# A change to a kernel

A Trainium2 kernel in raw Bass. Each change is traced through the code before it is run; then its result is given, and at the end why.

## The inputs

From the reference program:

~~~python
kernel_name = 'mk_dlrm_tower_d1_rec_r8_a25f33'
~~~

The reference program's inputs, by name, type and shape:

~~~text
dense_ctx: float32 [512, 16]
ids: int32 [512, 32]
tbl_0: float32 [125000, 64]
tbl_1: float32 [125000, 64]
tbl_2: float32 [125000, 64]
tbl_3: float32 [1250, 64]
tbl_4: float32 [1000, 64]
tbl_5: float32 [12500, 64]
tbl_6: float32 [12500, 64]
tbl_7: float32 [12500, 64]
tbl_8: float32 [1250, 64]
tbl_9: float32 [1250, 64]
tbl_10: float32 [1000, 64]
tbl_11: float32 [1250, 64]
tbl_12: float32 [1250, 64]
tbl_13: float32 [1000, 64]
tbl_14: float32 [1250, 64]
tbl_15: float32 [1250, 64]
tbl_16: float32 [1000, 64]
tbl_17: float32 [1250, 64]
tbl_18: float32 [1250, 64]
tbl_19: float32 [1000, 64]
tbl_20: float32 [1250, 64]
tbl_21: float32 [1250, 64]
tbl_22: float32 [1250, 64]
tbl_23: float32 [1250, 64]
tbl_24: float32 [1250, 64]
tbl_25: float32 [12500, 64]
tbl_26: float32 [1250, 64]
tbl_27: float32 [12500, 64]
tbl_28: float32 [12500, 64]
tbl_29: float32 [1250, 64]
tbl_30: float32 [12500, 64]
tbl_31: float32 [1250, 64]
W_top1: float32 [272, 512]
b_top1: float32 [512]
W_top2: float32 [512, 256]
b_top2: float32 [256]
W_top3: float32 [256, 1]
L0_rec_W0: float32 [128, 1024]
L0_rec_b0: float32 [128]
L0_rec_W1: float32 [128, 4096]
L0_rec_b1: float32 [128]
~~~

## The kernel

This version passes the check below.

~~~python
import concourse.bass as bass
from concourse import mybir
from contextlib import ExitStack
import numpy as np
B = 512
M = 32
D = 64
O = 128
HALF = M // 2
SHIFTS = 4
LAST = 4
PAIRS = SHIFTS * HALF + LAST
GRAM = HALF // 2
COLS = PAIRS + GRAM + 1
VCOLS = PAIRS + 1
UNIT = 32
SUB = UNIT // 2
GROUP = 8
UNITS = 4
CHUNK = UNIT * UNITS
CHUNKS = B // CHUNK
PER_GATHER = 128 // M
TILES = UNIT // PER_GATHER
TOP1, TOP2 = 512, 256
DENSE = 16
BANK = 512
W1_PARTS = (0, 2, 8, 16, 24, 32)
def build(nc, table, ids, base, w1t, w0p, w0x, w0g, cin_b, top1, top1d, top2, top3, b_top, dense, out):
    F32, I32 = mybir.dt.float32, mybir.dt.int32
    ALU, ACT = mybir.AluOpType, mybir.ActivationFunctionType
    with ExitStack() as ctx:
        def sb(name, cols, dt=F32):
            return ctx.enter_context(nc.sbuf_tensor(name, [128, cols], dt))
        def sem(name):
            return ctx.enter_context(nc.semaphore(name))
        def at(t, col, dims, part=0, parts=128):
            row = t[:, :].ap[0][0]
            return bass.AP(t[:, :].tensor, part * row + col, [[row, parts]] + dims)
        t_sb = sb("t_sb", 2 * COLS * CHUNK)
        coef = sb("coef", VCOLS * O)
        coef_t_at = COLS * CHUNK
        rows = sb("rows", UNITS * TILES * D)
        prod = [sb(f"prod{n}", SUB * 2 * COLS) for n in range(4)]
        xbd = [sb(f"xbd{n}", UNIT * 2 * M) for n in range(2)]
        xx = [sb(f"xx{n}", UNIT * 2 * HALF) for n in range(2)]
        w1_sb = sb("w1_sb", M * O)
        w0p_sb = sb("w0p_sb", 4 * VCOLS)
        w0x_sb = sb("w0x_sb", 2 * 2 * HALF * HALF)
        w0g_sb = w0x_sb
        ident = sb("ident", 128)
        cin_bias = sb("cin_bias", 4)
        top_bias = sb("top_bias", 6)
        top3_sb = sb("top3_sb", 2)
        idx = sb("idx", UNITS * CHUNKS * TILES, I32)
        cross = coef
        pair_in, cross_in, base_in = 0, 2 * 4 * VCOLS, 2 * 4 * VCOLS + 4 * HALF * HALF
        ids_in = base_in + idx.shape[1]
        top1_at, top1d_at = 0, 2 * TOP1
        top2_at = top1d_at + 128
        dense_at = top2_at + 4 * TOP2
        z_at = dense_at + B
        hid1, hid2 = prod[0:2], prod[2]
        psum = ctx.enter_context(nc.psum_tensor("psum", [128, 8 * BANK], F32))
        def bank(n, col=0, cols=BANK, part=0, parts=128):
            return psum[part:part + parts, n * BANK + col:n * BANK + col + cols]
        XT = 0
        SPARE = 1
        TG = 2
        ACC = 6
        L3 = TG + 2
        L1 = XT
        C_BANKS = (ACC, ACC + 1, SPARE, TG)
        W_BANKS = (ACC, ACC + 1, SPARE)
        ids_in_sb = sem("ids_in_sb")
        w0p_in_sb, w0x_in_sb = sem("w0p_in_sb"), sem("w0x_in_sb")
        w1_in_sb = [sem(f"w1_in_sb{n}") for n in range(len(W1_PARTS) - 1)]
        small_in_sb = sem("small_in_sb")
        top_in_sb = sem("top_in_sb")
        w0g_in_sb = sem("w0g_in_sb")
        idx_ready = sem("idx_ready")
        ident_zero, ident_ready = sem("ident_zero"), sem("ident_ready")
        gathered = [sem(f"gathered{s}") for s in range(UNITS)]
        xt_done = sem("xt_done")
        xx_ready = sem("xx_ready")
        xbd_ready = sem("xbd_ready")
        prod_ready = sem("prod_ready")
        fills_ready = sem("fills_ready")
        w0_ready = sem("w0_ready")
        bias_ready = sem("bias_ready")
        t_done = sem("t_done")
        t_copied = [sem(f"t_copied{p}") for p in range(2)]
        cin1_done = sem("cin1_done")
        t_free = sem("t_free")
        u_done = sem("u_done")
        u_pairs = sem("u_pairs")
        u_cross = sem("u_cross")
        fold_step = sem("fold_step")
        pool_step = sem("pool_step")
        coef_tr = sem("coef_tr")
        coef_ready = [sem(f"coef_ready{n}") for n in range(2)]
        acc_free = sem("acc_free")
        l1_done, l1_ready = sem("l1_done"), sem("l1_ready")
        l2_done, l2_ready = sem("l2_done"), sem("l2_ready")
        l3_done, l3_ready = sem("l3_done"), sem("l3_ready")
        stored = sem("stored")
        W_PARTS = [(14, 16, 17, 19), (19, 21, 23, 25), (25, 27, 29, 32)]
        TOP_DMAS = 3 + 2 * TOP1 // 128
        W_ROWS = 8
        V_GROUPS = -(-VCOLS // 4)
        COPIER = [n % 3 // 2 for n in range(V_GROUPS)]
        DVE_SHIFTS, POOL_SHIFTS = range(0, 5), range(5, 8)
        FOLD_AT = 6 * TILES + 2
        def wait(eng, s, n):
            if not isinstance(n, int) or n > 0:
                eng.wait_ge(s, n)
        block = ctx.enter_context(nc.Block())
        @block.sync
        def _(sp):
            sp.dma_start(at(t_sb, ids_in, [[1, idx.shape[1]]]).bitcast(I32), ids).then_inc(ids_in_sb, 16)
            for n, (x0, x1) in enumerate(zip(W1_PARTS, W1_PARTS[1:])):
                sp.dma_start(w1_sb[:, x0 * O:x1 * O], w1t[:, x0 * O:x1 * O]).then_inc(w1_in_sb[n], 16)
            sp.dma_start(cin_bias[:, 0:2], cin_b).then_inc(small_in_sb, 16)
            sp.dma_start(top_bias[:, :], b_top).then_inc(small_in_sb, 16)
            sp.wait_ge(u_done, 2 * M)
            sp.dma_start(w0g_sb[:, :], w0g).then_inc(w0g_in_sb, 16)
            sp.dma_start(w1_sb[:, top1_at:top1_at + 2 * TOP1], top1).then_inc(top_in_sb, 16)
            sp.dma_start(w1_sb[:, top2_at:top2_at + 4 * TOP2], top2).then_inc(top_in_sb, 16)
            sp.dma_start(top3_sb[:, :], top3).then_inc(top_in_sb, 16)
            for j in range(TOP1 // 128):
                sp.dma_start(w1_sb[32 * j:32 * j + DENSE, top1d_at:top1d_at + 128], top1d[:, 128 * j:128 * (j + 1)])\
                    .then_inc(top_in_sb, 16)
                sp.dma_start(w1_sb[32 * j:32 * j + DENSE, dense_at:dense_at + B], dense).then_inc(top_in_sb, 16)
            sp.wait_ge(l3_ready, 2)
            row = prod[3][:, :].ap[0][0]
            sp.dma_start(out, bass.AP(prod[3][:, :].tensor, 0, [[32 * row, 4], [1, B // 4]])).then_inc(stored, 16)
            sp.wait_ge(stored, 16)
        def transpose_rows(pe, q, s):
            u = UNITS * q + s
            pe.wait_ge(gathered[s], (q + 1) * 16 * TILES)
            wait(pe, xx_ready, 2 * u)
            wait(pe, xbd_ready, 2 * u)
            for t in range(TILES // 2):
                c = (s * TILES + 2 * t) * D
                last = pe.matmul(bank(XT, 128 * t, 128), rows[:, c:c + 2 * D], ident[:, :],
                                 is_transpose=True, start=True, stop=True)
            last.then_inc(xt_done, 1)
        def copy_xx(act, q, s, g, ks):
            for k in ks:
                src = at(psum, XT * BANK + HALF * k, [[M, SUB], [0, 2], [1, HALF]], D * g, D)
                dst = at(xx[s % 2], g * SUB * 2 * HALF, [[2 * HALF, SUB], [HALF, 2], [1, HALF]], D * k, D)
                last = act.activation(dst, src, ACT.Copy)
            if k == 1:
                last.then_inc(xx_ready, 1)
        def copy_xbd(act, q, s, g, ks):
            for k in ks:
                src = at(psum, XT * BANK, [[M, SUB], [1, M]], D * g, D)
                dst = at(xbd[s % 2], g * SUB * 2 * M + M * k, [[2 * M, SUB], [1, M]], D * k, D)
                last = act.activation(dst, src, ACT.Copy)
            if k == 1:
                last.then_inc(xbd_ready, 1)
        def t_group(pe, q, s, v):
            u = UNITS * q + s
            g = v // 2
            if v % 2 == 0:
                pe.wait_ge(xbd_ready, 2 * u + g + 1)
                pe.wait_ge(prod_ready, 2 * u + g + 1)
            for p in range(2):
                wait(pe, t_copied[p], 4 * u + v - 1)
            for n in range(GROUP // 2):
                for p in range(2):
                    b = (v % 2) * GROUP + p * GROUP // 2 + n
                    last = pe.matmul(bank(TG + 2 * (v % 2) + n // 2, (n % 2) * 2 * COLS, 2 * COLS, D * p, D),
                                     xbd[s % 2][:, (g * SUB + b) * 2 * M:(g * SUB + b + 1) * 2 * M],
                                     prod[2 * (s % 2) + g][:, 2 * b * COLS:2 * (b + 1) * COLS],
                                     start=True, stop=True)
            last.then_inc(t_done, 1)
        def copy_t(eng, copy, p, q, t_at, s, v):
            u = UNITS * q + s
            if s == 0 and v == 0:
                wait(eng, t_free, q)
            eng.wait_ge(t_done, 4 * u + v + 1)
            for e in range(2):
                src = at(psum, (TG + 2 * (v % 2)) * BANK + e * COLS, [[BANK, 2], [2 * COLS, 2], [1, COLS]], D * p, D)
                c = s * UNIT + v * GROUP + p * GROUP // 2
                dst = t_sb[D * e:D * (e + 1), bass.ds(t_at + c, 1)]
                dst = bass.AP(dst.tensor, dst.offset, [list(dst.ap[0]), [2, 2], [1, 2], [CHUNK, COLS]])
                last = copy(dst, src)
            last.then_inc(t_copied[p], 1)
        def act_copy_t(act, q, t_at, s, v, p=0):
            copy_t(act, lambda o, i: act.activation(o, i, ACT.Copy), p, q, t_at, s, v)
        def dve_copy_t(dve, q, t_at, s, v):
            copy_t(dve, dve.tensor_copy, 1, q, t_at, s, v)
        def act_xx(act, q, s, g, ks=(0, 1)):
            u = UNITS * q + s
            act.wait_ge(xt_done, u + 1)
            wait(act, prod_ready, 2 * (u - 2) + g + 1)
            copy_xx(act, q, s, g, ks)
        def act_xbd(act, q, s, g, ks=(0, 1)):
            u = UNITS * q + s
            act.wait_ge(xt_done, u + 1)
            wait(act, t_done, 4 * (u - 2) + 2 * (g + 1))
            copy_xbd(act, q, s, g, ks)
        def products(dve, q, s, g, part=None):
            u = UNITS * q + s
            p, x, x0 = prod[2 * (s % 2) + g], xx[s % 2], g * SUB * 2 * HALF
            row, xrow = 2 * COLS, 2 * HALF
            if part in (None, 0):
                dve.wait_ge(xx_ready, 2 * u + g + 1)
                wait(dve, t_done, 4 * (u - 2) + 2 * (g + 1))
            for e in range(2):
                if part in (None, e):
                    dve.tensor_tensor(at(p, e * COLS, [[row, SUB], [HALF, SHIFTS], [1, HALF]]),
                                      at(x, x0, [[xrow, SUB], [0, SHIFTS], [1, HALF]]),
                                      at(x, x0 + SHIFTS * e, [[xrow, SUB], [1, SHIFTS], [1, HALF]]), ALU.mult)
            if part in (None, 2):
                dve.tensor_tensor(at(p, SHIFTS * HALF, [[row, SUB], [COLS, 2], [1, LAST]]),
                                  at(x, x0, [[xrow, SUB], [LAST, 2], [1, LAST]]),
                                  at(x, x0 + HALF // 2, [[xrow, SUB], [LAST, 2], [1, LAST]]), ALU.mult)
                dve.tensor_copy(at(p, PAIRS, [[row, SUB], [COLS, 2], [1, GRAM]]),
                                at(x, x0, [[xrow, SUB], [GRAM, 2], [1, GRAM]])).then_inc(prod_ready, 1)
        def weight_products(pe, x):
            if x in W1_PARTS:
                pe.wait_ge(w1_in_sb[W1_PARTS.index(x)], 16)
            k, y = divmod(x, HALF)
            w = w1_sb[:, x * O:(x + 1) * O]
            if x == 0:
                pe.wait_ge(w0_ready, 1)
            wait(pe, u_cross, x - 1)
            pe.matmul(bank(W_BANKS[2 * x % 3], 0, 4 * VCOLS), w, w0p_sb[:, :], start=True, stop=True)\
                .then_inc(u_done, 1)
            c = (2 * k * HALF + y) * HALF
            if x == 0:
                pe.wait_ge(w0_ready, 2)
            wait(pe, u_pairs, x)
            pe.matmul(bank(W_BANKS[(2 * x + 1) % 3], 0, HALF * HALF), w, w0x_sb[:, c:c + HALF * HALF],
                      start=True, stop=True).then_inc(u_done, 1)
        def copy_pairs(act, x):
            act.wait_ge(u_done, 2 * x + 1)
            src = at(psum, W_BANKS[2 * x % 3] * BANK, [[VCOLS, 4], [1, VCOLS]])
            act.activation(at(t_sb, coef_t_at + x, [[M, 4], [128, VCOLS]]), src, ACT.Copy).then_inc(u_pairs, 1)
        def copy_cross(dve, x):
            dve.wait_ge(u_done, 2 * x + 2)
            dve.tensor_copy(cross[:, x * HALF * HALF:(x + 1) * HALF * HALF],
                            bank(W_BANKS[(2 * x + 1) % 3], 0, HALF * HALF)).then_inc(u_cross, 1)
        XS, KS = HALF * HALF, HALF ** 3
        def add_cross(eng, e, i, k, dims, src, src_dims):
            dst = coef_t_at + i * 128 + 2 * M * e + HALF + HALF * k
            return eng.tensor_tensor(at(t_sb, dst, dims), at(t_sb, dst, dims), at(cross, src, src_dims), ALU.add)
        def fold_first(eng, shifts, step):
            for e in range(2):
                mine = [s for s in shifts if s // SHIFTS == e]
                for k in range(2 if mine else 0):
                    last = add_cross(eng, e, mine[0] % SHIFTS * HALF, k,
                                     [[HALF * 128, len(mine)], [128, HALF], [1, HALF]],
                                     k * KS + mine[0] * HALF, [[HALF, len(mine)], [XS, HALF], [1, HALF]])
            for e in range(2 if 0 in shifts else 0):
                last = add_cross(eng, e, SHIFTS * HALF, 0, [[HALF, 2], [128, LAST], [1, HALF]],
                                 LAST * e * XS + HALF // 2 * HALF, [[KS, 2], [XS, LAST], [1, HALF]])
            last.then_inc(step, 1)
        def fold_second(eng, shifts, step):
            for s in shifts:
                e, i = divmod(s, SHIFTS)
                for h, n in ((0, HALF - s), (HALF - s, s)) if s else ():
                    last = add_cross(eng, e, i * HALF + h, 0, [[HALF, 2], [128, n], [1, HALF]],
                                     (h + s) % HALF * XS + (HALF - s) * HALF, [[KS, 2], [XS, n], [1, HALF]])
            for e in range(2 if 0 in shifts else 0):
                last = add_cross(eng, e, SHIFTS * HALF, 0, [[HALF, 2], [128, LAST], [1, HALF]],
                                 (HALF // 2 + LAST * e) * XS + HALF // 2 * HALF, [[KS, 2], [XS, LAST], [1, HALF]])
            last.then_inc(step, 1)
        def transpose_coef(pe, n):
            if n == 0:
                pe.wait_ge(fold_step, 2)
            if n == HALF // 4:
                pe.wait_ge(fold_step, 3)
                pe.wait_ge(pool_step, 2)
            if n >= 4:
                pe.wait_ge(coef_ready[COPIER[n - 4]], COPIER[:n - 3].count(COPIER[n - 4]))
            for i in range(4 * n, min(4 * n + 4, VCOLS)):
                c = coef_t_at + i * 128
                last = pe.matmul(bank(C_BANKS[n % 4], (i - 4 * n) * 128, 128), t_sb[:, c:c + 128],
                                 ident[:, :], is_transpose=True, start=True, stop=True)
            last.then_inc(coef_tr if n < V_GROUPS - 1 else t_free, 1)
        def copy_coef(eng, copy, n):
            if n == COPIER.index(COPIER[n]):
                eng.wait_ge(fold_step, 3)
                eng.wait_ge(pool_step, 2)
            c = min(4, VCOLS - 4 * n) * O
            if n < V_GROUPS - 1:
                eng.wait_ge(coef_tr, n + 1)
            else:
                eng.wait_ge(t_free, 1)
            copy(coef[:, 4 * n * O:4 * n * O + c], bank(C_BANKS[n % 4], 0, c)).then_inc(coef_ready[COPIER[n]], 1)
        CIN = [(ACC + 1, w0g_sb, i * O, (PAIRS + i) * CHUNK, i == 0, i == GRAM - 1) for i in range(GRAM)]
        CIN += [(ACC, coef, i * O, (i if i < PAIRS else COLS - 1) * CHUNK, i == 0, i == VCOLS - 1) for i in range(VCOLS)]
        def cin(pe, c, t_at, part):
            if part == 0:
                for p in range(2):
                    pe.wait_ge(t_copied[p], (c + 1) * UNITS * 4)
                wait(pe, acc_free, 2 * c)
            for n, w, wc, tc, first, end in CIN[len(CIN) * part // 4:len(CIN) * (part + 1) // 4]:
                last = pe.matmul(bank(n, 0, CHUNK), w[:, wc:wc + O], t_sb[:, bass.ds(t_at + tc, CHUNK)],
                                 start=first, stop=end)
                if end:
                    last.then_inc(cin1_done if n == ACC + 1 else t_free, 1)
        def copy_z(act, q):
            for n, done in ((1, cin1_done), (0, t_free)):
                act.wait_ge(done, q + 2 - n)
                act.activation(w1_sb[:, bass.ds(z_at + (1 - n) * B + q * CHUNK, CHUNK)], bank(ACC + n, 0, CHUNK),
                               ACT.Identity, bias=cin_bias[:, 3 - n:4 - n]).then_inc(acc_free, 1)
        def chunk(step, q, far, final=False):
            for s in range(UNITS):
                ahead = (q, s + far) if s + far < UNITS else (None if final else (q + 1, s + far - UNITS))
                step(q, s, ahead)
        @block.gpsimd
        def _(pool):
            pool.memset(ident[:, :], 0.0).then_inc(ident_zero, 1)
            pool.wait_ge(ident_zero, 1)
            pool.affine_select(out=ident[:, :], in_=ident[:, :], compare_op=ALU.not_equal, fill=1.0, base=0,
                               pattern=[[-1, 128]], channel_multiplier=1).then_inc(ident_ready, 1)
            pool.wait_ge(idx_ready, 1)
            for u in range(CHUNKS * UNITS):
                s = u % UNITS
                if u >= UNITS:
                    pool.wait_ge(xt_done, u - UNITS + 1)
                for n in range(TILES):
                    c = (s * TILES + n) * D
                    g = u * TILES + n
                    if g == FOLD_AT:
                        pool.wait_ge(u_pairs, M)
                        pool.wait_ge(u_cross, M)
                        fold_first(pool, POOL_SHIFTS, pool_step)
                        pool.wait_ge(pool_step, 1)
                        fold_second(pool, POOL_SHIFTS, pool_step)
                    pool.indirect_dma_start(rows[:, c:c + D], None, table[:, :],
                                            bass.IndirectOffsetOnAxis(ap=idx[:, g:g + 1], axis=0))\
                        .then_inc(gathered[s], 16)
        @block.tensor
        def _(pe):
            pe.wait_ge(ident_ready, 1)
            def weights(start, end):
                for x in range(start, end):
                    weight_products(pe, x)
            weights(0, W_ROWS)
            transpose_rows(pe, 0, 0)
            weights(W_ROWS, W_PARTS[0][0])
            transpose_rows(pe, 0, 1)
            pe.wait_ge(fills_ready, 1)
            for s, (x0, x1, x2, x3) in enumerate(W_PARTS):
                t_group(pe, 0, s, 0)
                t_group(pe, 0, s, 1)
                weights(x0, x1)
                t_group(pe, 0, s, 2)
                weights(x1, x2)
                t_group(pe, 0, s, 3)
                weights(x2, x3)
                transpose_rows(pe, (s + 2) // UNITS, (s + 2) % UNITS)
            for v in range(4):
                t_group(pe, 0, 3, v)
            pe.wait_ge(u_pairs, M)
            pe.wait_ge(u_cross, M)
            for p in range(2):
                pe.wait_ge(t_copied[p], UNITS * 4)
            for n in range(V_GROUPS):
                transpose_coef(pe, n)
                if n == V_GROUPS // 2:
                    transpose_rows(pe, 1, 1)
            for n in range(2):
                pe.wait_ge(coef_ready[n], COPIER.count(n))
            pe.wait_ge(w0g_in_sb, 16)
            def step(q, s, ahead, last_at):
                for v in range(4):
                    t_group(pe, q, s, v)
                if ahead:
                    transpose_rows(pe, *ahead)
                cin(pe, q - 1, last_at, s)
            with pe.Fori(1, CHUNKS - 1) as q:
                t_last = pe.snap((q + 1) % 2 * (COLS * CHUNK))
                chunk(lambda q, s, ahead: step(q, s, ahead, t_last), q, 2)
            c = CHUNKS - 1
            chunk(lambda q, s, ahead: step(q, s, ahead, (c - 1) % 2 * COLS * CHUNK), c, 2, final=True)
            pe.wait_ge(top_in_sb, TOP_DMAS * 16)
            pe.wait_ge(xx_ready, 2 * CHUNKS * UNITS)
            pe.wait_ge(xbd_ready, 2 * CHUNKS * UNITS)
            for p in range(2):
                pe.wait_ge(t_copied[p], CHUNKS * UNITS * 4 - 1)
            for j in range(TOP1 // 128):
                pe.matmul(bank(L1 + j), w1_sb[32 * j:32 * j + DENSE, top1d_at:top1d_at + 128],
                          w1_sb[32 * j:32 * j + DENSE, dense_at:dense_at + B], start=True, stop=False)
            for part in range(4):
                cin(pe, c, c % 2 * COLS * CHUNK, part)
            for n in range(2):
                pe.wait_ge(acc_free, 2 * CHUNKS - 1 + n)
                for j in range(TOP1 // 128):
                    c = top1_at + n * TOP1 + 128 * j
                    last = pe.matmul(bank(L1 + j), w1_sb[:, c:c + 128], w1_sb[:, z_at + n * B:z_at + (n + 1) * B],
                                     start=False, stop=(n == 1))
                    if n == 1:
                        last.then_inc(l1_done, 1)
            for j in range(TOP2 // 128):
                for n in range(TOP1 // 128):
                    if j == 0:
                        pe.wait_ge(l1_ready, n + 1)
                    c = top2_at + n * TOP2 + 128 * j
                    last = pe.matmul(bank(ACC + j), w1_sb[:, c:c + 128],
                                     hid1[n // 2][:, n % 2 * B:(n % 2 + 1) * B], start=(n == 0), stop=(n == 3))
                last.then_inc(l2_done, 1)
            for n in range(TOP2 // 128):
                pe.wait_ge(l2_ready, n + 1)
                for j in range(4):
                    c = n * B + j * B // 4
                    last = pe.matmul(bank(L3, 0, B // 4, 32 * j, 1), top3_sb[:, n:n + 1],
                                     hid2[:, c:c + B // 4], start=(n == 0), stop=(n == 1), tile_position=(0, 32 * j))
            last.then_inc(l3_done, 1)
        @block.scalar
        def _(act):
            def pairs(start, end):
                for x in range(start, end):
                    copy_pairs(act, x)
            act.dma_start(at(t_sb, base_in, [[1, idx.shape[1]]]).bitcast(I32), base).then_inc(ids_in_sb, 16)
            act.dma_start(at(t_sb, pair_in, [[1, 2 * 4 * VCOLS]]), w0p).then_inc(w0p_in_sb, 16)
            act.dma_start(at(t_sb, cross_in, [[1, 4 * HALF * HALF]]), w0x).then_inc(w0x_in_sb, 16)
            def rows_pieces(s):
                return [(f, s, g, (k,)) for f in (act_xx, act_xbd) for g in range(2) for k in range(2)]
            def piece(pieces, n):
                for f, s, g, ks in pieces[:n]:
                    f(act, 0, s, g, ks)
                del pieces[:n]
            pairs(0, W_ROWS)
            act.wait_ge(fills_ready, 1)
            pieces = rows_pieces(0)
            piece(pieces, 2)
            for x in range(W_ROWS, W_PARTS[0][0]):
                pairs(x, x + 1)
                piece(pieces, 1)
            for s, (x0, x1, x2, x3) in enumerate(W_PARTS):
                pieces = rows_pieces(s + 1)
                piece(pieces, 2)
                act_copy_t(act, 0, 0, s, 0)
                piece(pieces, 1)
                act_copy_t(act, 0, 0, s, 1)
                for x in range(x0, x3):
                    if x == x1:
                        act_copy_t(act, 0, 0, s, 2)
                    if x == x2:
                        act_copy_t(act, 0, 0, s, 3)
                    pairs(x, x + 1)
                    piece(pieces, 1)
            for v in range(4):
                act_copy_t(act, 0, 0, 3, v)
                if v == 0:
                    act.wait_ge(t_copied[1], 3 * 4)
                act_copy_t(act, 0, 0, 3, v, p=1)
                if v % 2:
                    act_xx(act, 1, 0, v // 2)
            for g in range(2):
                act_xbd(act, 1, 0, g)
            for n in range(V_GROUPS):
                if COPIER[n] == 0:
                    copy_coef(act, lambda o, i: act.activation(o, i, ACT.Copy), n)
            for g in range(2):
                act_xx(act, 1, 1, g)
            for g in range(2):
                act_xbd(act, 1, 1, g)
            def step(q, s, ahead, t_at):
                for v in range(4):
                    act_copy_t(act, q, t_at, s, v)
                if ahead:
                    act_xx(act, *ahead, 0)
                    act_xx(act, *ahead, 1)
                    act_xbd(act, *ahead, 0)
                    act_xbd(act, *ahead, 1)
                if s == UNITS - 1:
                    copy_z(act, q - 1)
            act.wait_ge(bias_ready, 1)
            act.wait_ge(u_done, 2 * M)
            with act.Fori(1, CHUNKS - 1) as q:
                t_at = act.snap(q % 2 * (COLS * CHUNK))
                chunk(lambda q, s, ahead: step(q, s, ahead, t_at), q, 2)
            c = CHUNKS - 1
            chunk(lambda q, s, ahead: step(q, s, ahead, c % 2 * COLS * CHUNK), c, 2, final=True)
            copy_z(act, c)
            for j in range(TOP1 // 128):
                act.wait_ge(l1_done, j + 1)
                act.activation(hid1[j // 2][:, j % 2 * B:(j % 2 + 1) * B], bank(L1 + j), ACT.Relu,
                               bias=top_bias[:, j:j + 1]).then_inc(l1_ready, 1)
            for j in range(TOP2 // 128):
                act.wait_ge(l2_done, j + 1)
                act.activation(hid2[:, j * B:(j + 1) * B], bank(ACC + j), ACT.Relu,
                               bias=top_bias[:, 4 + j:5 + j]).then_inc(l2_ready, 1)
            act.wait_ge(l3_done, 1)
            for j in range(2):
                last = act.activation(at(prod[3], 0, [[1, B // 4]], 32 * j, 1), bank(L3, 0, B // 4, 32 * j, 1), ACT.Copy)
            last.then_inc(l3_ready, 1)
        @block.vector
        def _(dve):
            dve.wait_ge(ids_in_sb, 32)
            n = idx.shape[1]
            dve.tensor_tensor(idx[:, :], at(t_sb, ids_in, [[1, n]]).bitcast(I32),
                              at(t_sb, base_in, [[1, n]]).bitcast(I32), ALU.add).then_inc(idx_ready, 1)
            dve.wait_ge(w0p_in_sb, 16)
            n = 4 * VCOLS
            dve.tensor_tensor(w0p_sb[:, :], t_sb[:, pair_in:pair_in + n], t_sb[:, pair_in + n:pair_in + 2 * n],
                              ALU.add).then_inc(w0_ready, 1)
            dve.wait_ge(w0x_in_sb, 16)
            n = HALF * HALF
            dve.tensor_tensor(at(w0x_sb, 0, [[2 * n, 2], [n, 2], [1, n]]), at(t_sb, cross_in, [[n, 2], [0, 2], [1, n]]),
                              at(t_sb, cross_in + 2 * n, [[n, 2], [0, 2], [1, n]]), ALU.add).then_inc(w0_ready, 1)
            def cross_copies(start, end):
                for x in range(start, end):
                    copy_cross(dve, x)
            part = UNIT * 2 * M // 4
            for n in range(8):
                cross_copies(n, n + 1)
                dve.memset(xbd[n // 4][:, n % 4 * part:(n % 4 + 1) * part], 0.0)
                last = dve.memset(at(prod[n // 2], COLS * (1 + SUB * (n % 2)) - 1, [[COLS, SUB]]), 1.0)
            last.then_inc(fills_ready, 1)
            dve.wait_ge(fills_ready, 1)
            for n in range(6):
                products(dve, 0, 0, n // 3, n % 3)
                cross_copies(8 + n, 9 + n)
            for s, (x0, x1, x2, x3) in enumerate(W_PARTS):
                dve_copy_t(dve, 0, 0, s, 0)
                products(dve, 0, s + 1, 0, 0)
                dve_copy_t(dve, 0, 0, s, 1)
                cross_copies(x0, x1)
                products(dve, 0, s + 1, 0, 1)
                dve_copy_t(dve, 0, 0, s, 2)
                cross_copies(x1, x2)
                products(dve, 0, s + 1, 0, 2)
                products(dve, 0, s + 1, 1, 0)
                dve_copy_t(dve, 0, 0, s, 3)
                if x3 < M:
                    cross_copies(x2, x2 + 1)
                    products(dve, 0, s + 1, 1, 1)
                    cross_copies(x2 + 1, x3)
                else:
                    cross_copies(x2, x3)
                    products(dve, 0, s + 1, 1, 1)
                products(dve, 0, s + 1, 1, 2)
            dve.wait_ge(u_pairs, M)
            dve.wait_ge(u_cross, M)
            fold_first(dve, DVE_SHIFTS, fold_step)
            dve.wait_ge(fold_step, 1)
            fold_second(dve, (0, SHIFTS), fold_step)
            fold_second(dve, [s for s in DVE_SHIFTS if s % SHIFTS], fold_step)
            copies = [n for n in range(V_GROUPS) if COPIER[n] == 1]
            for n in range(6):
                products(dve, 1, 0, n // 3, n % 3)
                for m in copies[n:n + 1]:
                    copy_coef(dve, dve.tensor_copy, m)
            dve.wait_ge(t_copied[1], UNITS * 4)
            def step(q, s, ahead, t_at):
                for g in range(2):
                    dve_copy_t(dve, q, t_at, s, 2 * g)
                    dve_copy_t(dve, q, t_at, s, 2 * g + 1)
                    if ahead:
                        products(dve, *ahead, g)
            dve.wait_ge(small_in_sb, 32)
            dve.tensor_scalar(cin_bias[:, 2:4], cin_bias[:, 0:2], float(D), None, ALU.mult).then_inc(bias_ready, 1)
            with dve.Fori(1, CHUNKS - 1) as q:
                t_at = dve.snap(q % 2 * (COLS * CHUNK))
                chunk(lambda q, s, ahead: step(q, s, ahead, t_at), q, 1)
            c = CHUNKS - 1
            chunk(lambda q, s, ahead: step(q, s, ahead, c % 2 * COLS * CHUNK), c, 1, final=True)
            dve.wait_ge(l3_done, 1)
            for j in range(2, 4):
                last = dve.tensor_copy(at(prod[3], 0, [[1, B // 4]], 32 * j, 1), bank(L3, 0, B // 4, 32 * j, 1))
            last.then_inc(l3_ready, 1)
def _pairs():
    out = np.zeros((2, 2, PAIRS, 2), np.int64)
    for e in range(2):
        for k in range(2):
            at = [(h, (h + s) % HALF) for s in range(SHIFTS * e, SHIFTS * (e + 1)) for h in range(HALF)]
            at += [(h, h + HALF // 2) for h in range(LAST * e, LAST * (e + 1))]
            out[e, k] = np.array(at) + HALF * k
    return out.reshape(4, PAIRS, 2)
def kernel(**inputs):
    import concourse.bacc as bacc
    from concourse import mybir as _mybir
    from concourse.bass_utils import run_bass_kernel_spmd
    a = {name: np.asarray(x) for name, x in inputs.items()}
    tables = [a[f"tbl_{f}"] for f in range(M)]
    starts = np.cumsum([0] + [t.shape[0] for t in tables])[:-1].astype(np.int32)
    ids = a["ids"].reshape(CHUNKS * UNITS, 2, TILES // 2, PER_GATHER, M).transpose(3, 4, 0, 2, 1).reshape(128, -1)
    base = np.ascontiguousarray(np.broadcast_to(np.tile(starts, PER_GATHER)[:, None], ids.shape))
    w0 = a["L0_rec_W0"].reshape(O, M, M)
    w1 = a["L0_rec_W1"].reshape(O, M, O)
    pairs = _pairs()
    w0p = np.zeros((O, 2, 4, VCOLS), w0.dtype)
    w0p[:, 0, :, :PAIRS] = w0[:, pairs[..., 0], pairs[..., 1]]
    other = pairs[..., 0] != pairs[..., 1]
    w0p[:, 1, :, :PAIRS][:, other] = w0[:, pairs[..., 1], pairs[..., 0]][:, other]
    w0p[:, 0, 0, PAIRS] = a["L0_rec_b0"]
    lo, hi = slice(0, HALF), slice(HALF, M)
    w0x = np.stack([w0[:, lo, hi], w0[:, hi, lo], w0[:, hi, lo].transpose(0, 2, 1), w0[:, lo, hi].transpose(0, 2, 1)], axis=1)
    w0g = w0.reshape(O, M, 2, 2, GRAM).transpose(3, 2, 1, 4, 0).reshape(128, GRAM * O)
    arrays = {
        "table": np.concatenate(tables, axis=0),
        "ids": ids,
        "base": base,
        "w1t": w1.transpose(2, 1, 0).reshape(O, M * O),
        "w0p": w0p.reshape(O, -1),
        "w0x": w0x.reshape(O, -1),
        "w0g": w0g,
        "cin_b": np.stack([a["L0_rec_b0"], a["L0_rec_b1"]], axis=1),
        "top1": a["W_top1"][:2 * O].reshape(2, O, TOP1).transpose(1, 0, 2).reshape(O, -1),
        "top1d": a["W_top1"][2 * O:],
        "top2": a["W_top2"].reshape(4, 128, TOP2).transpose(1, 0, 2).reshape(128, -1),
        "top3": a["W_top3"].reshape(2, 128).T,
        "b_top": np.concatenate([a["b_top1"].reshape(4, 128), a["b_top2"].reshape(2, 128)], axis=0).T,
        "dense": a["dense_ctx"].T,
    }
    arrays = {name: np.ascontiguousarray(x) for name, x in arrays.items()}
    nc = bacc.Bacc("TRN2", target_bir_lowering=False, num_devices=1)
    args = [nc.dram_tensor(name, x.shape, _mybir.dt.from_np(x.dtype), kind="ExternalInput").ap()
            for name, x in arrays.items()]
    out = nc.dram_tensor("out", (4, B // 4), _mybir.dt.float32, kind="ExternalOutput").ap()
    build(nc, *args, out)
    r = run_bass_kernel_spmd(nc, [arrays], core_ids=[0])
    return r.results[0]["out"].reshape(B, 1)
~~~

## The check

Each version is built for the chip and then run in the instruction-level simulator with its race detector on. The run must end, and the outputs must be finite and agree with the reference within bounds. A version can fail by a data race, a semaphore race, a deadlock, NaN or inf, wrong values, a read of memory that it has not written, or a refusal by the build. The simulator fills memory that was never written with NaN and refuses most reads of bytes that still belong to an earlier tile.

## Change 1, to the kernel above

~~~diff
--- before.py
+++ after.py
@@ -119,6 +119,8 @@
             sp.dma_start(at(t_sb, ids_in, [[1, idx.shape[1]]]).bitcast(I32), ids).then_inc(ids_in_sb, 16)
             for n, (x0, x1) in enumerate(zip(W1_PARTS, W1_PARTS[1:])):
                 sp.dma_start(w1_sb[:, x0 * O:x1 * O], w1t[:, x0 * O:x1 * O]).then_inc(w1_in_sb[n], 16)
+                if n == 0:
+                    sp.dma_start(at(t_sb, cross_in, [[1, 4 * HALF * HALF]]), w0x).then_inc(w0x_in_sb, 16)
             sp.dma_start(cin_bias[:, 0:2], cin_b).then_inc(small_in_sb, 16)
             sp.dma_start(top_bias[:, :], b_top).then_inc(small_in_sb, 16)
             sp.wait_ge(u_done, 2 * M)
@@ -307,33 +309,10 @@
                 act.wait_ge(done, q + 2 - n)
                 act.activation(w1_sb[:, bass.ds(z_at + (1 - n) * B + q * CHUNK, CHUNK)], bank(ACC + n, 0, CHUNK),
                                ACT.Identity, bias=cin_bias[:, 3 - n:4 - n]).then_inc(acc_free, 1)
-        def chunk(step, q, far, final=False):
+        def chunk(step, q, final=False):
             for s in range(UNITS):
-                ahead = (q, s + far) if s + far < UNITS else (None if final else (q + 1, s + far - UNITS))
-                step(q, s, ahead)
-        @block.gpsimd
-        def _(pool):
-            pool.memset(ident[:, :], 0.0).then_inc(ident_zero, 1)
-            pool.wait_ge(ident_zero, 1)
-            pool.affine_select(out=ident[:, :], in_=ident[:, :], compare_op=ALU.not_equal, fill=1.0, base=0,
-                               pattern=[[-1, 128]], channel_multiplier=1).then_inc(ident_ready, 1)
-            pool.wait_ge(idx_ready, 1)
-            for u in range(CHUNKS * UNITS):
-                s = u % UNITS
-                if u >= UNITS:
-                    pool.wait_ge(xt_done, u - UNITS + 1)
-                for n in range(TILES):
-                    c = (s * TILES + n) * D
-                    g = u * TILES + n
-                    if g == FOLD_AT:
-                        pool.wait_ge(u_pairs, M)
-                        pool.wait_ge(u_cross, M)
-                        fold_first(pool, POOL_SHIFTS, pool_step)
-                        pool.wait_ge(pool_step, 1)
-                        fold_second(pool, POOL_SHIFTS, pool_step)
-                    pool.indirect_dma_start(rows[:, c:c + D], None, table[:, :],
-                                            bass.IndirectOffsetOnAxis(ap=idx[:, g:g + 1], axis=0))\
-                        .then_inc(gathered[s], 16)
+                step(q, s, [(q, s + n) if s + n < UNITS else (None if final else (q + 1, s + n - UNITS))
+                            for n in range(3)])
         @block.tensor
         def _(pe):
             pe.wait_ge(ident_ready, 1)
@@ -370,14 +349,14 @@
             def step(q, s, ahead, last_at):
                 for v in range(4):
                     t_group(pe, q, s, v)
-                if ahead:
-                    transpose_rows(pe, *ahead)
+                if ahead[2]:
+                    transpose_rows(pe, *ahead[2])
                 cin(pe, q - 1, last_at, s)
             with pe.Fori(1, CHUNKS - 1) as q:
                 t_last = pe.snap((q + 1) % 2 * (COLS * CHUNK))
-                chunk(lambda q, s, ahead: step(q, s, ahead, t_last), q, 2)
+                chunk(lambda q, s, ahead: step(q, s, ahead, t_last), q)
             c = CHUNKS - 1
-            chunk(lambda q, s, ahead: step(q, s, ahead, (c - 1) % 2 * COLS * CHUNK), c, 2, final=True)
+            chunk(lambda q, s, ahead: step(q, s, ahead, (c - 1) % 2 * COLS * CHUNK), c, final=True)
             pe.wait_ge(top_in_sb, TOP_DMAS * 16)
             pe.wait_ge(xx_ready, 2 * CHUNKS * UNITS)
             pe.wait_ge(xbd_ready, 2 * CHUNKS * UNITS)
@@ -418,7 +397,6 @@
                     copy_pairs(act, x)
             act.dma_start(at(t_sb, base_in, [[1, idx.shape[1]]]).bitcast(I32), base).then_inc(ids_in_sb, 16)
             act.dma_start(at(t_sb, pair_in, [[1, 2 * 4 * VCOLS]]), w0p).then_inc(w0p_in_sb, 16)
-            act.dma_start(at(t_sb, cross_in, [[1, 4 * HALF * HALF]]), w0x).then_inc(w0x_in_sb, 16)
             def rows_pieces(s):
                 return [(f, s, g, (k,)) for f in (act_xx, act_xbd) for g in range(2) for k in range(2)]
             def piece(pieces, n):
@@ -426,11 +404,12 @@
                     f(act, 0, s, g, ks)
                 del pieces[:n]
             pairs(0, W_ROWS)
-            act.wait_ge(fills_ready, 1)
             pieces = rows_pieces(0)
             piece(pieces, 2)
             for x in range(W_ROWS, W_PARTS[0][0]):
                 pairs(x, x + 1)
+                if len(pieces) == 4:
+                    act.wait_ge(fills_ready, 1)
                 piece(pieces, 1)
             for s, (x0, x1, x2, x3) in enumerate(W_PARTS):
                 pieces = rows_pieces(s + 1)
@@ -459,25 +438,23 @@
                     copy_coef(act, lambda o, i: act.activation(o, i, ACT.Copy), n)
             for g in range(2):
                 act_xx(act, 1, 1, g)
-            for g in range(2):
-                act_xbd(act, 1, 1, g)
             def step(q, s, ahead, t_at):
                 for v in range(4):
                     act_copy_t(act, q, t_at, s, v)
-                if ahead:
-                    act_xx(act, *ahead, 0)
-                    act_xx(act, *ahead, 1)
-                    act_xbd(act, *ahead, 0)
-                    act_xbd(act, *ahead, 1)
+                    if v < 2 and ahead[1]:
+                        act_xbd(act, *ahead[1], v)
+                if ahead[2]:
+                    act_xx(act, *ahead[2], 0)
+                    act_xx(act, *ahead[2], 1)
                 if s == UNITS - 1:
                     copy_z(act, q - 1)
             act.wait_ge(bias_ready, 1)
             act.wait_ge(u_done, 2 * M)
             with act.Fori(1, CHUNKS - 1) as q:
                 t_at = act.snap(q % 2 * (COLS * CHUNK))
-                chunk(lambda q, s, ahead: step(q, s, ahead, t_at), q, 2)
+                chunk(lambda q, s, ahead: step(q, s, ahead, t_at), q)
             c = CHUNKS - 1
-            chunk(lambda q, s, ahead: step(q, s, ahead, c % 2 * COLS * CHUNK), c, 2, final=True)
+            chunk(lambda q, s, ahead: step(q, s, ahead, c % 2 * COLS * CHUNK), c, final=True)
             copy_z(act, c)
             for j in range(TOP1 // 128):
                 act.wait_ge(l1_done, j + 1)
@@ -553,15 +530,15 @@
                 for g in range(2):
                     dve_copy_t(dve, q, t_at, s, 2 * g)
                     dve_copy_t(dve, q, t_at, s, 2 * g + 1)
-                    if ahead:
-                        products(dve, *ahead, g)
+                    if ahead[1]:
+                        products(dve, *ahead[1], g)
             dve.wait_ge(small_in_sb, 32)
             dve.tensor_scalar(cin_bias[:, 2:4], cin_bias[:, 0:2], float(D), None, ALU.mult).then_inc(bias_ready, 1)
             with dve.Fori(1, CHUNKS - 1) as q:
                 t_at = dve.snap(q % 2 * (COLS * CHUNK))
-                chunk(lambda q, s, ahead: step(q, s, ahead, t_at), q, 1)
+                chunk(lambda q, s, ahead: step(q, s, ahead, t_at), q)
             c = CHUNKS - 1
-            chunk(lambda q, s, ahead: step(q, s, ahead, c % 2 * COLS * CHUNK), c, 1, final=True)
+            chunk(lambda q, s, ahead: step(q, s, ahead, c % 2 * COLS * CHUNK), c, final=True)
             dve.wait_ge(l3_done, 1)
             for j in range(2, 4):
                 last = dve.tensor_copy(at(prod[3], 0, [[1, B // 4]], 32 * j, 1), bank(L3, 0, B // 4, 32 * j, 1))
~~~

### Trace

1. Hunks in order.
   - Hunk 1 (sync): after the first `w1_sb` load, a DMA of `w0x` into `t_sb` at `cross_in`, incrementing `w0x_in_sb` by 16.
   - Hunk 2 (helpers): `chunk` drops `far` and passes a list of three `ahead` entries. The whole `@block.gpsimd` block goes: `ident` memset and `affine_select`, `fold_first`/`fold_second` on `POOL_SHIFTS`, the indirect gathers into `rows`. Semaphores touched: `ident_zero`, `ident_ready`, `idx_ready`, `xt_done`, `u_pairs`, `u_cross`, `pool_step`, `gathered`.
   - Hunk 3 (tensor): `step` uses `ahead[2]`.
   - Hunk 4 (scalar): the `w0x` DMA leaves.
   - Hunk 5: `act.wait_ge(fills_ready, 1)` moves into the `W_ROWS` loop under `len(pieces) == 4`.
   - Hunk 6: the `act_xbd(act, 1, 1, g)` loop goes; `step` now does `act_xbd` on `ahead[1]` and `act_xx` on `ahead[2]`.
   - Hunk 7 (vector): `products` uses `ahead[1]`.

2. The `w0x` load. Writer: `sp.dma_start(at(t_sb, cross_in, [[1, 4 * HALF * HALF]]), w0x).then_inc(w0x_in_sb, 16)`. Issued once, in the `n == 0` trip. Reader: `dve.wait_ge(w0x_in_sb, 16)` and then the add into `w0x_sb`. The old issue on ACT is deleted, so the semaphore still gets exactly 16. The column range 1208 to 2231 does not overlap `pair_in` (0 to 8*VCOLS, with PAIRS = 68, VCOLS = 69, hence 552) or `ids_in`. Recomputing: 2*4*69 = 552, so `cross_in` is 552, 1024 columns long, ending at 1576; `base_in` is 1576, and `ids_in` follows after the 128 columns of `idx`. The earlier figure of 1208 was wrong; the regions are disjoint. The Trainium skill's DMA page says the full 16 means all data landed, which holds here with one DMA on the semaphore. No fault.

3. The removed gpsimd block. Which waits go with it, and which waits elsewhere relied on its increments?
   - `ident_ready` was incremented only by `pool.affine_select(...).then_inc(ident_ready, 1)`.
   - `gathered[s]` was incremented only by `pool.indirect_dma_start(...).then_inc(gathered[s], 16)`.
   - `pool_step` was passed only as `fold_first(pool, POOL_SHIFTS, pool_step)` and `fold_second(pool, POOL_SHIFTS, pool_step)`.

   Does another hunk put the block back under another place or name? The hunk headers give a line shift: -307,33 to +309,10 removes 23 net, taking the shift from +2 to -21; the next hunk is -370 to +349, a shift of -21. Hunk -418 to +397 is again -21, -426 to +404 is -22 after one line lost, -459 to +438 is -21 after one line gained, and -553 to +530 is -23. Every shift is accounted for by the shown lines, so nothing is added unseen between hunks. The added lines contain no `pool`, no `ident_ready` and no `indirect_dma_start`. The unchanged code in the sync, scalar and vector blocks has no such increment either.

4. First consumer. The tensor block opens with `pe.wait_ge(ident_ready, 1)`, retained as context in hunk 2. The semaphore stays at 0, since no instruction in the program increments it. PE therefore stops before `weights(0, W_ROWS)`, at its first instruction. No matmul is issued, and `u_done`, `xt_done`, `t_done`, `coef_tr`, `t_free` stay 0.

5. What the others do meanwhile.
   - ACT issues the `base` and `w0p` DMAs, then `pairs(0, W_ROWS)` reaches `copy_pairs(act, 0)` with `act.wait_ge(u_done, 1)`: stuck.
   - DVE passes `ids_in_sb` at 32 (two DMAs), writes `idx`, passes `w0p_in_sb` and `w0x_in_sb`, writes `w0p_sb` and `w0x_sb`, and then `cross_copies(0, 1)` runs `dve.wait_ge(u_done, 2)`: stuck.
   - SP issues six-odd loads and stops at `sp.wait_ge(u_done, 2 * M)`, needing 64.

   All four live engines wait on `ident_ready` directly or through `u_done`.

6. Could a race or unwritten read come before the stop? What runs is the input DMAs and the three DVE adds. Two DMAs add to `ids_in_sb`, and the wait is for 32, their full sum. `w0p_in_sb`, `w0x_in_sb` and each `w1_in_sb[n]` have one DMA each. The adds read the `t_sb` regions from step 2 after those waits and write `idx`, `w0p_sb`, `w0x_sb`, which nobody else touches before the stop. `ident` and `rows` are now unwritten, but their readers sit behind the PE wait, so an unwritten read is not reached.

7. Remaining changes, briefly.
   - `fills_ready` on ACT: `rows_pieces` has 8 entries; `piece(pieces, 2)` leaves 6, so at x = 8 length 6, x = 9 length 5, x = 10 length 4 and the wait is issued. Pieces 0 to 3 are `act_xx`, writing `xx`; the fifth is the first `act_xbd`, which writes `xbd`, memset by DVE. The wait stands directly before that piece, so the memset is ordered.
   - `xbd` for (1, 1): formerly before the loop, now done by `step(q=1, s=0)` through `ahead[1] = (1, 1)`, with v = 0, 1. In that step the tensor block's `transpose_rows` of (1, 2) waits `xbd_ready` at 2*6 = 12, which this supplies, while u = 5 t_groups come after it. `act_xbd` for u = 5 asks for `t_done` 4*3 + 2(g+1), at most 16, from unit 3, already met by then. No cycle arises here.
   - Last chunk: at s = 3, `ahead[1]` and `ahead[2]` are None, both guarded; at s = 2, `ahead[2]` is None, and PE, ACT agree.
   - The signature: every remaining call is `chunk(lambda ..., q)` or with `final=True`; none passes `far`. `ahead` lists fit their indexing.

8. A second consequence of the removal: even past `ident_ready`, `transpose_rows(pe, 0, 0)` has `pe.wait_ge(gathered[0], 16 * TILES)`, and `copy_coef` has `pool_step` at 2. None can be met.

9. Weighing. The rearranged `xbd` order and the moved load trace clean. The loss of the gpsimd block is certain on every schedule: `pe.wait_ge(ident_ready, 1)` has no increment anywhere, and ACT, DVE and SP come to wait on `u_done`. Nothing racy precedes that point. Whether the builder objects to an engine without a block is not shown. The forecast is a hang.

Verdict before the run: it deadlocks (chance of passing: 2 in 100).

### Result

The version deadlocked.

~~~text
DeadlockException: Deadlock detected!
simulate(): machine quiescent with 29 timeline(s) still parked — deadlock:
  core 0 I-1757: parked on SemWait { wait: SyncWait { sync_type: semaphore, id: 130, ant_name: Some("u_done"), wait_mode: sem_ge_imm, wait_value: Some(1), wait_reg: None }, receive_overhead_ns: 8 }
  core 0 I-2569: parked on SemWait { wait: SyncWait { sync_type: semaphore, id: 130, ant_name: Some("u_done"), wait_mode: sem_ge_imm, wait_value: Some(2), wait_reg: None }, receive_overhead_ns: 7 }
[cut]
~~~

## Trying a fix

Steps 3 and 4 found it. In the message, `u_done` with value 1 is `copy_pairs(act, 0)` and with value 2 is `copy_cross(dve, 0)`; the PE wait on `ident_ready` is likely among the cut lines. The repair must restore the increments of `ident_ready`, `gathered` and `pool_step` with their work.

~~~diff
--- before.py
+++ after.py
@@ -314,4 +314,27 @@
                 step(q, s, [(q, s + n) if s + n < UNITS else (None if final else (q + 1, s + n - UNITS))
                             for n in range(3)])
+        @block.gpsimd
+        def _(pool):
+            pool.memset(ident[:, :], 0.0).then_inc(ident_zero, 1)
+            pool.wait_ge(ident_zero, 1)
+            pool.affine_select(out=ident[:, :], in_=ident[:, :], compare_op=ALU.not_equal, fill=1.0, base=0,
+                               pattern=[[-1, 128]], channel_multiplier=1).then_inc(ident_ready, 1)
+            pool.wait_ge(idx_ready, 1)
+            for u in range(CHUNKS * UNITS):
+                s = u % UNITS
+                if u >= UNITS:
+                    pool.wait_ge(xt_done, u - UNITS + 1)
+                for n in range(TILES):
+                    c = (s * TILES + n) * D
+                    g = u * TILES + n
+                    if g == FOLD_AT:
+                        pool.wait_ge(u_pairs, M)
+                        pool.wait_ge(u_cross, M)
+                        fold_first(pool, POOL_SHIFTS, pool_step)
+                        pool.wait_ge(pool_step, 1)
+                        fold_second(pool, POOL_SHIFTS, pool_step)
+                    pool.indirect_dma_start(rows[:, c:c + D], None, table[:, :],
+                                            bass.IndirectOffsetOnAxis(ap=idx[:, g:g + 1], axis=0))\
+                        .then_inc(gathered[s], 16)
         @block.tensor
         def _(pe):
~~~

The restored block supplies the identity, the gathered rows and the pool folds, so PE can start and `u_done` can rise. The first fault could hide one in the new `xbd` order. There, `transpose_rows(pe, 1, 2)` needs `xbd_ready` at 12, and the two `act_xbd` calls for unit 5 supply it in step 0 of chunk 1. The late `fills_ready` wait still precedes the first `xbd` write, so a pass is likely. Chance of passing: 93 in 100.

The patched version passed the check.

The run confirms that the patched version ends with right values and no reported race; it was not run on a chip. The patch cures the fault: PE gets a real identity matrix and real gathered rows. It adds no order beyond the kernel before the change. It gives up only the removal of the block, which was the fault. The cause's placing of the PE wait among the cut lines is a guess, marked likely.

## Why change 1 failed

A `wait_ge` for a positive count never ends on a semaphore that is at 0 and that nothing increments; the code alone decides this case. Before the change, `pool.affine_select(...).then_inc(ident_ready, 1)` released PE's first wait. The Trainium skill's page on debugging hangs lists unsatisfiable semaphore waits as a usual cause of a kernel hang, so a chip would hang too (not run).

The trace in hindsight. The forecast of a hang was right, and steps 4 and 5 decided it.

One count is false. Step 5 says SP "issues six-odd loads"; SP issues nine DMAs before its stop: `ids`, five `w1_sb` parts, `w0x`, `cin_b` and `b_top`. The outcome does not depend on it.

Step 2's "1208 to 2231" was put right within that step to 552 through 1575.

Step 8's further missing increments, `gathered` and `pool_step`, are real, and the restored block supplies them in the patched version. That version keeps the moved `w0x` load, the later `fills_ready` wait and the new `act_xbd` order, so its pass supports step 7 in the simulator.

To carry over. When a diff removes an engine's whole block, list every semaphore that the block incremented and search the remaining engines for waits on each one. Here a retained first wait on `ident_ready` was enough to stop all of them.
